# A change to a kernel

A Trainium2 kernel in raw Bass. Each change is traced through the code before it is run; then its result is given, and at the end why.

## The inputs

From the reference program:

~~~python
kernel_name = 'mk_gnn_ffn_d1_gnn_r32_3e41f7'
~~~

The reference program's inputs, by name, type and shape:

~~~text
x: float32 [50000, 256]
src: int32 [50000]
dst: int32 [50000]
L0_gnn_W1: float32 [256, 256]
L0_gnn_b1: float32 [256]
L0_gnn_W2: float32 [256, 256]
L0_gnn_b2: float32 [256]
L0_ffn_W_fx: float32 [256, 512]
L0_ffn_b_fx: float32 [512]
L0_ffn_W_x: float32 [256, 512]
L0_ffn_b_x: float32 [512]
L0_ffn_W_slice: float32 [64, 64]
L0_ffn_b_slice: float32 [64]
L0_ffn_W_q: float32 [64, 64]
L0_ffn_W_k: float32 [64, 64]
L0_ffn_W_v: float32 [64, 64]
L0_ffn_W_out: float32 [512, 256]
L0_ffn_b_out: float32 [256]
L0_ffn_temperature: float32 [1, 8, 1, 1]
~~~

## The kernel

This version passes the check below. Parts that the changes do not touch are left out, as marked.

~~~python
from contextlib import ExitStack
import concourse.bass as bass
from concourse import mybir
F32 = mybir.dt.float32
F32R = mybir.dt.float32r
BF16 = mybir.dt.bfloat16
I32 = mybir.dt.int32
ACT = mybir.ActivationFunctionType
ALU = mybir.AluOpType
AX = mybir.AxisListType
P = 128
D = 256
KD = D // P
SLOTS = 4
GROUP = P * SLOTS
HEADS = 8
HD = 64
SL = 64
HS = HEADS * SL
CH = HS // P
# ... lines 21 to 26 stand in the diff
    step = GROUP * 2
    return (n + step - 1) // step * step
def wait(engine, semaphore, value):
    if isinstance(value, int) and value <= 0:
        return
    engine.wait_ge(semaphore, value)
def carry(engine, passed):
    engine.sem_inc(passed, 1)
def loop(engine, m, group):
    for b in range(RING):
        group(0, b)
    if m.iters > 3:
        with engine.Fori(1, m.iters - 2) as it:
            for b in range(RING):
                group(it, b)
    for it in range(max(1, m.iters - 2), m.iters):
        for b in range(RING if it < m.iters - 1 else m.last):
# ... lines 44 to 46 left out
def ring_wait(engine, semaphores, it, b, increment, uses_back=0):
    wait(engine, semaphores[b], increment * (it + 1 - uses_back))
def shifted_group(m, it, b, by):
    if isinstance(it, int) and RING * it + b + by >= m.ng:
        return None
    return it + (b + by) // RING, (b + by) % RING
def edge_group(dram, g):
    view = dram[0:dram.shape[0] // GROUP * GROUP, :].rearrange("(g j p) d -> g p j d", p=P, j=SLOTS)
    return view[bass.ds(g, 1), :, :, :].rearrange("g p j d -> p (g j) d")
def grouped(dram, width):
    return dram[0:dram.shape[0] // GROUP * GROUP, :].rearrange(
        "(g p j) d -> g p (j d)", p=P, j=SLOTS)
def one_group(view, g, width):
    return view[bass.ds(g, 1), :, :].rearrange("g p (j d) -> p (g j) d", d=width)
# ... lines 61 to 70 left out
def count_degrees(nc, m):
# ... lines 72 to 75 left out
    with ExitStack() as ctx:
        sb = lambda n, s, d=F32: ctx.enter_context(nc.sbuf_tensor(n, s, d))
        sem = lambda n: ctx.enter_context(nc.semaphore(n))
# ... lines 79 to 92 left out
        before, ones = sb("before", [P, P]), sb("ones", [P, P])
# ... lines 94 to 96 left out
        dst_in, prev_in, rows_in, zeroed = sem("dst_in"), sem("prev_in"), sem("rows_in"), sem("zeroed")
# ... lines 98 to 104 left out
        def _(sp):
            sp.dma_start(m.dst_i[:, :], m.dst_cols).then_inc(dst_in, 16)
            sp.dma_start(prev_i[:, :], m.prev_cols).then_inc(prev_in, 16)
            sp.dma_start(m.src_i[:, :], m.src_cols).then_inc(rows_in, 16)
            sp.dma_start(m.b1[:, :], m.b1_dram.partition_broadcast(P)).then_inc(rows_in, 16)
            sp.dma_start(m.b2[:, :], m.b2_dram.partition_broadcast(P)).then_inc(rows_in, 16)
            sp.dma_start(m.b_out[:, :], m.b_out_dram.partition_broadcast(P)).then_inc(rows_in, 16)
            sp.wait_ge(zeroed, 1)
            for table in m.table:
                sp.dma_start(table[m.np:m.np + GROUP, :].rearrange("(p j) d -> p (j d)", j=SLOTS),
                             zeros[:, :]).then_inc(rows_in, 16)
            sp.wait_ge(rows_in, 96)
        @block.gpsimd
        def _(pool):
# ... lines 119 to 143 left out
            def group(it, b):
# ... lines 145 to 151 left out
                pool.tensor_copy(lo_now[:, b % 2, :], lo_f[:, bass.ds(g * SLOTS, SLOTS)]).then_inc(lo_copied, 1)
# ... lines 153 to 160 left out
        def _(dve):
# ... lines 162 to 174 left out
            dve.tensor_scalar(hi_f[:, :], hi_i[:, :], float(-(nt // 2)), None, ALU.add).then_inc(digits, 1)
            dve.wait_ge(digits, 2)
            dve.wait_ge(consts, 2)
            def group(it, b):
                g = RING * it + b
                for j in range(SLOTS):
                    t = g * SLOTS + j
                    wait(dve, counted, t - ring_tiles + 1)
                    dve.tensor_scalar(hot_hi[:, b * SLOTS + j, :], iota_hi[:, :], hi_f[:, bass.ds(t, 1)], None,
# ... lines 184 to 189 left out
            def link(done):
                links[0] += 1
                done.then_inc(linked, 1)
# ... lines 193 to 198 left out
            dve.tensor_scalar(degree[:, :], counts[:, :], 1.0, 1e-12, ALU.add, ALU.max).then_inc(degree_ok, 1)
# ... lines 200 to 250 left out
def transform(nc, m, conv):
# ... lines 252 to 254 left out
    with ExitStack() as ctx:
        sb = lambda n, s, d=F32: ctx.enter_context(nc.sbuf_tensor(f"{n}{conv}", s, d))
        new_semaphore = cleared_semaphores(nc, ctx)
        sem = lambda n: new_semaphore(f"{n}{conv}")
# ... lines 259 to 266 left out
        mean_var = sb("mean_var", [P, 2, SLOTS, 2])
# ... lines 268 to 274 left out
        if conv == 0:
            base = sb("base_now", [P, RING, SLOTS, D])
            scale, shift = sb("scale", [P, RING, SLOTS]), sb("shift", [P, RING, SLOTS])
            scale_ok, scaled, base_ok = sem("scale_ok"), sem("scaled"), sem("base_ok")
            base_stored = [sem(f"base_stored{b}_") for b in range(RING)]
        else:
            row_now = sb("row_now", [P, RING, SLOTS], I32)
            squares = sb("squares", [P, D])
            found_in = [sem(f"found_in{b}_") for b in range(RING)]
            row_ok, made_safe, squared = sem("row_ok"), sem("made_safe"), sem("squared")
        w_in, w_split = sem("w_in"), sem("w_split")
        rows_in = [sem(f"rows_in{b}_") for b in range(RING)]
        stored = [sem(f"stored{b}_") for b in range(RING)]
        stats_ok, mean_ok, var_ok, cent_ok = sem("stats_ok"), sem("mean_ok"), sem("var_ok"), sem("cent_ok")
# ... lines 289 to 296 left out
        def _(sp):
            sp.dma_start(w[:, :, :], weights.rearrange("(k p) n -> p k n", p=P)).then_inc(w_in, 16)
            ahead = RING + conv
            def load(g, b):
# ... lines 301 to 304 left out
                sp.dma_start(rows[:, b, :, :], one_group(source, g, D)).then_inc(rows_in[b], 16)
# ... lines 306 to 323 left out
        def _(dve):
# ... lines 325 to 329 left out
            def rest_of(it, b, h):
# ... lines 331 to 333 left out
                dve.tensor_tensor(lo[:, k, :, :, :], turned[:, k, :, :, :], hi[:, k, :, :, :].bitcast(F32),
                                  ALU.subtract).then_inc(lo_ok, 1)
            def row_factor(it, b):
                g, c = RING * it + b, b % 2
                wait(dve, out_ok, 2 * (g - 3))
                dve.tensor_tensor(factor[:, b, :], inverse[:, c, :], m.dinv[:, bass.ds(g * SLOTS, SLOTS)],
                                  ALU.mult).then_inc(factor_ok, 1)
# ... lines 341 to 411 left out
        def _(pool):
# ... lines 413 to 421 left out
            def group(it, b):
# ... lines 423 to 426 left out
                for j in range(SLOTS):
                    pool.indirect_dma_start(
                        out=rows[:, b, j, :], out_offset=None, in_=m.table[0],
                        in_offset=bass.IndirectOffsetOnAxis(ap=row_now[:, b, j:j + 1], axis=0), compute_op=ALU.add
# ... lines 431 to 433 left out
        def _(act):
# ... lines 435 to 437 left out
            def sum_squares(it, b, h):
                g, c = RING * it + b, b % 2
                for j in (2 * h, 2 * h + 1):
                    act.wait_ge(cent_ok, SLOTS * g + j + 1)
                    wait(act, squared, SLOTS * g + j)
                    act.activation(squares[:, :], cent[:, c, j, :], ACT.Square,
                                   accum_out=var[:, c, j:j + 1]).then_inc(squared, 1)
# ... lines 445 to 447 left out
            def make_base(it, b):
                act.wait_ge(scale_ok, 2 * (RING * it + b + 1))
                ring_wait(act, base_stored, it, b, 16, uses_back=1)
                for j in range(SLOTS):
                    act.activation(base[:, b, j, :], rows[:, b, j, :], ACT.Identity,
                                   bias=shift[:, b, j:j + 1], scale=scale[:, b, j:j + 1]).then_inc(scaled, 1)
# ... lines 454 to 458 left out
            def scale_product(it, b, h):
# ... lines 460 to 464 left out
                for j in (2 * h, 2 * h + 1):
                    done = act.activation(out[:, b, j, :], product[:, place(b, h), j % 2, :], ACT.Copy,
                                          scale=factor[:, b, j:j + 1])
# ... lines 468 to 498 left out
        def _(pe):
            pe.wait_ge(w_split, 2)
            def turn(it, b, h):
# ... lines 502 to 504 left out
                for i in range(2):
                    for c in range(KD):
                        done = pe.transpose(turned[:, place(b, h), i, c, :],
                                            cent[:, b % 2, 2 * h + i, c * P:(c + 1) * P], m.ident[:, :])
                done.then_inc(turned_ok, 1)
            def multiply(it, b, h):
# ... lines 511 to 513 left out
                for i in range(2):
# ... lines 515 to 519 left out
                    for c in range(KD):
                        done = pe.matmul(product[:, k, i, :], lo[:, k, i, c, :], w_hi[:, c, :],
# ... lines 522 to 538 left out
def sum_sorted_edges(nc, m, conv):
    messages, table = m.messages[conv], m.table[conv]
    with ExitStack() as ctx:
        sb = lambda n, s, d=F32: ctx.enter_context(nc.sbuf_tensor(f"s_{n}{conv}", s, d))
        new_semaphore = cleared_semaphores(nc, ctx)
        sem = lambda n: new_semaphore(f"s_{n}{conv}")
# ... lines 545 to 550 left out
        total = [ctx.enter_context(nc.psum_tensor(f"s_total{i}_{conv}", [P, D], F32)) for i in range(SLOTS)]
# ... lines 552 to 554 left out
        src_ok, same_ok, total_ok, merged_ok = (sem(n) for n in ("src_ok", "same_ok", "total_ok", "merged_ok"))
        block = ctx.enter_context(nc.Block())
        @block.sync
        def _(sp):
# ... lines 559 to 562 left out
            def group(it, b):
# ... lines 564 to 568 left out
                sp.dma_start(edge_group(table, g), merged[:, b, :, :]).then_inc(stored[b], 16)
# ... lines 570 to 575 left out
        def _(dve):
            def sources(it, b):
                ring_wait(dve, gathered, it, b, 64, uses_back=1)
                dve.tensor_copy(src_now[:, b, :], m.src_i[:, bass.ds((RING * it + b) * SLOTS, SLOTS)]
                                ).then_inc(src_ok, 1)
            def group(it, b):
# ... lines 582 to 585 left out
                ring_wait(dve, row_in, it, b, 16)
                wait(dve, total_ok, SLOTS * (g - 1))
# ... lines 588 to 596 left out
        def _(pool):
            def group(it, b):
                g = RING * it + b
                pool.wait_ge(src_ok, g + 1)
                wait(pool, total_ok, SLOTS * (g - RING + 1))
                carry(pool, m.pool_passed)
                for j in range(SLOTS):
                    pool.indirect_dma_start(
                        out=got[:, b, j, :], out_offset=None, in_=messages,
                        in_offset=bass.IndirectOffsetOnAxis(ap=src_now[:, b, j:j + 1], axis=0)
# ... lines 607 to 609 left out
        def _(pe):
            def own(it, b, j):
                g = RING * it + b
                t = g * SLOTS + j
                if j == 0:
                    ring_wait(pe, gathered, it, b, 64)
# ... lines 616 to 618 left out
                done = pe.matmul(total[j][:, :], same[:, b % 2, j, :], got[:, b, j, :], start=True, stop=first)
                if first:
                    done.then_inc(total_ok, 1)
            def carried(it, b, j):
# ... lines 623 to 627 left out
                pe.matmul(total[j][:, :], same_as_last[:, b % 2, j, :], before, start=False, stop=True
                          ).then_inc(total_ok, 1)
# ... lines 630 to 641 left out
        def _(act):
            def group(it, b):
                ring_wait(act, stored, it, b, 16, uses_back=1)
                for j in range(SLOTS):
                    t = (RING * it + b) * SLOTS + j
                    act.wait_ge(total_ok, t + 1)
                    act.activation(merged[:, b, j, :], total[j][:, :], ACT.Copy).then_inc(merged_ok, 1)
            loop(act, m, group)
def sum_any_edges(nc, m, conv):
    first_block = [0, 1, 3, 6]
    messages, table = m.messages[conv], m.table[conv]
    table_rows = grouped(table, D)
    with ExitStack() as ctx:
        sb = lambda n, s, d=F32: ctx.enter_context(nc.sbuf_tensor(f"{n}{conv}", s, d))
        new_semaphore = cleared_semaphores(nc, ctx)
        sem = lambda n: new_semaphore(f"{n}{conv}")
# ... lines 658 to 669 left out
        total = ctx.enter_context(nc.psum_tensor(f"total{conv}", [P, 2, SLOTS, D], F32))
# ... lines 671 to 675 left out
        total_ok, merged_ok, zeroed, cleared = sem("total_ok"), sem("merged_ok"), sem("any_zeroed"), sem("cleared")
# ... lines 677 to 698 left out
        def _(dve):
            def pair(i, b):
# ... lines 701 to 705 left out
                wait(dve, total_ok, 2 * (g - 1))
# ... lines 707 to 712 left out
                for q in range(SLOTS):
                    dve.scalar_tensor_tensor(
# ... lines 715 to 717 left out
                        accum_out=n_before[:, b, q:q + 1]).then_inc(before_ok, 1)
# ... lines 719 to 724 left out
                dve.tensor_tensor(moved[:, b, :], not_owner[:, b, :], to_spare[:, b, :], ALU.mult
# ... lines 726 to 728 left out
                dve.tensor_tensor(target[:, b, :], moved[:, b, :], m.dst_f[:, cols], ALU.add
# ... lines 730 to 732 left out
        def _(pool):
            pool.memset(zeros[:, :, :], 0.0).then_inc(zeroed, 1)
            def gather(g, b):
                pool.wait_ge(src_ok, g + 1)
                wait(pool, total_ok, 2 * (g - 1))
                carry(pool, m.pool_passed)
                for q in range(SLOTS):
                    pool.indirect_dma_start(
                        out=got[:, b, q, :], out_offset=None, in_=messages,
                        in_offset=bass.IndirectOffsetOnAxis(ap=src_now[:, b, q:q + 1], axis=0)
                    ).then_inc(gathered[b], 16)
            def scatter(i, b):
# ... lines 745 to 749 left out
                for q in range(SLOTS):
                    pool.indirect_dma_start(
                        out=table, out_offset=bass.IndirectOffsetOnAxis(ap=target[:, b, q:q + 1], axis=0),
                        in_=merged[:, b, q, :], in_offset=None, compute_op=ALU.add
# ... lines 754 to 765 left out
        def _(pe):
            def pair(i, b):
# ... lines 768 to 770 left out
                for h in range(2):
                    wait(pe, merged_ok, 2 * (g - 2) + h + 1)
                    for owner in (2 * h, 2 * h + 1):
                        for q in range(owner, SLOTS):
                            done = pe.matmul(total[:, b, owner, :],
                                             same[:, b, first_block[q] + owner, :], got[:, b, q, :],
                                             start=q == owner, stop=q == SLOTS - 1)
                    done.then_inc(total_ok, 1)
            pairs(pe, pair)
        @block.scalar
        def _(act):
            def pair(i, b):
                g = i * 2 + b
                wait(act, added[b], 64 * i)
                for h in range(2):
                    act.wait_ge(total_ok, 2 * g + h + 1)
                    act.activation(merged[:, b, 2 * h:2 * h + 2, :], total[:, b, 2 * h:2 * h + 2, :],
                                   ACT.Copy).then_inc(merged_ok, 1)
            pairs(act, pair)
def prepare_attention(nc, m):
    with ExitStack() as ctx:
        sb = lambda n, s, d=F32: ctx.enter_context(nc.sbuf_tensor(n, s, d))
        sem = lambda n: ctx.enter_context(nc.semaphore(n))
        wx_t = sb("wx_t", [HD, HEADS, D])
        w_slice = sb("w_slice", [HD, SL])
        bx_t = sb("bx_t", [HD, HEADS])
        b_slice = sb("b_slice", [1, SL])
        temp, clipped, inv_temp = sb("temp", [P, HEADS]), sb("clipped", [P, HEADS]), sb("inv_temp", [P, HEADS])
        bias0, bias = sb("bias0", [1, HS]), sb("bias", [1, HS])
        rest1, rest2 = sb("rest1", [1, HS]), sb("rest2", [1, HS])
        parts = sb("parts", [1, 3, HS], BF16)
        folded = ctx.enter_context(nc.psum_tensor("folded", [P, KD, HS], F32))
        bias_ps = ctx.enter_context(nc.psum_tensor("bias_ps", [1, HS], F32))
# ... lines 804 to 817 left out
        def _(pool):
            pool.memset(m.ones3[:, :], 1.0).then_inc(m.const_ok, 1)
            pool.memset(m.y[:, :, :, D:D + 2], 1.0).then_inc(m.const_ok, 1)
            pool.memset(m.half[:, :], -0.5).then_inc(m.const_ok, 1)
            pool.wait_ge(m.const_ok, 3)
        @block.tensor
        def _(pe):
            pe.wait_ge(inputs_in, 80)
            for c in range(KD):
                for h in range(HEADS):
                    pe.matmul(folded[:, c, h * SL:(h + 1) * SL], wx_t[:, h, c * P:(c + 1) * P],
                              w_slice[:, :], start=True, stop=True)
            for h in range(HEADS):
                done = pe.matmul(bias_ps[:, h * SL:(h + 1) * SL], bx_t[:, h:h + 1], w_slice[:, :],
                                 start=True, stop=True)
            done.then_inc(projected, 1)
        @block.vector
        def _(dve):
# ... lines 836 to 841 left out
            for c in range(KD):
                dve.tensor_tensor(m.w_logit[:, c, :].rearrange("p (h s) -> p h s", h=HEADS),
                                  folded[:, c, :].rearrange("p (h s) -> p h s", h=HEADS),
                                  inv_temp[:, :, None].to_broadcast([P, HEADS, SL]), ALU.mult
                                  ).then_inc(projected, 1)
            heads = lambda a: a[:, :].rearrange("p (h s) -> p h s", h=HEADS)
            dve.tensor_tensor(heads(bias0), heads(bias_ps),
                              b_slice[:, None, :].to_broadcast([1, HEADS, SL]), ALU.add).then_inc(step, 1)
            dve.wait_ge(step, 3)
            dve.tensor_tensor(heads(bias), heads(bias0),
                              inv_temp[0:1, :, None].to_broadcast([1, HEADS, SL]), ALU.mult).then_inc(step, 1)
            dve.wait_ge(step, 4)
            dve.tensor_copy(parts[:, 0, :], bias[:, :]).then_inc(step, 1)
            dve.wait_ge(step, 5)
            dve.tensor_tensor(rest1[:, :], bias[:, :], parts[:, 0, :], ALU.subtract).then_inc(step, 1)
            dve.wait_ge(step, 6)
            dve.tensor_copy(parts[:, 1, :], rest1[:, :]).then_inc(step, 1)
            dve.wait_ge(step, 7)
            dve.tensor_tensor(rest2[:, :], rest1[:, :], parts[:, 1, :], ALU.subtract).then_inc(step, 1)
            dve.wait_ge(step, 8)
            dve.tensor_copy(parts[:, 2, :], rest2[:, :]).then_inc(step, 1)
            dve.wait_ge(projected, 3)
            dve.tensor_copy(m.w_hi[:, :, :], m.w_logit[:, :, :]).then_inc(projected, 1)
            dve.wait_ge(projected, 4)
            dve.tensor_tensor(m.w_lo[:, :, :], m.w_logit[:, :, :], m.w_hi[:, :, :].bitcast(F32), ALU.subtract
                              ).then_inc(projected, 1)
            dve.wait_ge(projected, 5)
def attend_tokens(nc, m):
    last_rows = (m.n - (m.ng - 1) * GROUP) // SLOTS
    message_rows, base_rows = grouped(m.messages[1], D), grouped(m.base, D)
    x1_dram, weights_dram = grouped(m.x1, D), grouped(m.slice_weights, HS)
    with ExitStack() as ctx:
        sb = lambda n, s, d=F32: ctx.enter_context(nc.sbuf_tensor(n, s, d))
        sem = lambda n: ctx.enter_context(nc.semaphore(n))
# ... lines 876 to 891 stand in the diff
        rows_in = [sem(f"a_rows_in{b}") for b in range(RING)]
# ... lines 893 to 906 stand in the diff
                    step(it, b, j)
            loop(engine, m, group)
        def tile_before(it, b, j, by):
            k = b * SLOTS + j - by
            return (it, k // SLOTS, k % SLOTS) if k >= 0 else (it - 1, RING - 1, SLOTS + k)
        number = lambda it, b, j: (RING * it + b) * SLOTS + j
# ... lines 913 to 919 stand in the diff
            def group(it, b):
                g = RING * it + b
                sp.wait_ge(x1_ok, SLOTS * (g + 1))
                sp.dma_start(one_group(x1_dram, g, D), x1[:, b % 2, :, :]).then_inc(x1_stored[b % 2], 16)
                later = shifted_group(m, it, b, RING - 1)
                if later is not None:
                    load(g + RING - 1, later[1])
                sp.wait_ge(weights_ok, SLOTS * (g + 1))
                sp.dma_start(one_group(weights_dram, g, HS), weights[:, b, :, :]).then_inc(w_stored[b], 16)
            for g in range(RING - 1):
                load(g, g)
            loop(sp, m, group)
            for b in range(2):
                sp.wait_ge(x1_stored[b], 8 * m.ng)
            for b in range(RING):
                sp.wait_ge(w_stored[b], 16 * slot_uses(m, b))
        @block.scalar
        def _(act):
            def copy_turned(t, par):
# ... lines 939 to 952 stand in the diff
        @block.gpsimd
        def _(pool):
            def find(it, b, j):
# ... lines 956 to 974 stand in the diff
                pool.tensor_tensor(rstd[:, b % 2, two], var[:, b % 2, two], m.half[:, :], ALU.pow
                                   ).then_inc(rstd_ok, 1)
            def normalise(it, b, j):
                t = number(it, b, j)
                pool.wait_ge(inv_ok, t + 1)
                wait(pool, tokens_ok, t - SLOTS * RING + 1)
                if j == 0:
                    ring_wait(pool, w_stored, it, b, 16, uses_back=1)
                pool.tensor_tensor(heads(weights[:, b, j, :]), heads(expd[:, j % 2, :]),
                                   per_head(inv_total[:, j % 2, :]), ALU.mult).then_inc(weights_ok, 1)
            def step(it, b, j):
                t = number(it, b, j)
                nxt, far = shifted_group(m, it, b, 1), shifted_group(m, it, b, 2)
                if 1 <= j < 3 and nxt is not None:
# ... lines 989 to 1003 stand in the diff
            normalise(m.iters - 1, m.last - 1, SLOTS - 1)
        @block.vector
        def _(dve):
            def rows_of(it, b):
                ring_wait(dve, found_in, it, b, 64, uses_back=1)
                dve.tensor_copy(row_now[:, b, :], m.node_row[:, bass.ds((RING * it + b) * SLOTS, SLOTS)]
                                ).then_inc(row_ok, 1)
            def residual_half(it, b, half):
# ... lines 1012 to 1020 stand in the diff
                for j in tiles:
                    dve.wait_ge(x1_ok, g * SLOTS + j + 1)
                    dve.bn_stats(stats[:, c, j, :], x1[:, c, j, :]).then_inc(stats_ok, 1)
                for j in tiles:
                    dve.wait_ge(stats_ok, g * SLOTS + j + 1)
                    carry(dve, m.dve_passed)
                    dve.bn_aggr(mean_var[:, c, j, :], stats[:, c, j, :]).then_inc(mean_ok, 1)
                dve.wait_ge(mean_ok, g * SLOTS + 2 * half + 2)
# ... lines 1029 to 1042 stand in the diff
                dve.tensor_tensor(y_lo[:, par, :, :], turned[par][:, :, :], y_hi[:, par, :, :].bitcast(F32),
# ... lines 1044 to 1050 stand in the diff
            def step(it, b, j):
                t = number(it, b, j)
                nxt, far = shifted_group(m, it, b, 1), shifted_group(m, it, b, 3)
# ... lines 1054 to 1060 stand in the diff
                if 1 <= j < 3 and nxt is not None:
                    residual_half(*nxt, j - 1)
# ... lines 1063 to 1079 stand in the diff
        @block.tensor
        def _(pe):
            def turn(it, b, j):
                t = number(it, b, j)
                pe.wait_ge(y_ok, t + 1)
                wait(pe, lo_ok, t - 1)
                for c in range(KD):
# ... lines 1087 to 1093 stand in the diff
                    pe.matmul(logits[par][:, :], y_hi[:, par, c, :], m.w_hi[:, c, :], start=False, stop=False)
                    pe.matmul(logits[par][:, :], y_hi[:, par, c, :], m.w_lo[:, c, :], start=False, stop=False)
                pe.wait_ge(lo_ok, t + 1)
                for c in range(KD):
                    done = pe.matmul(logits[par][:, :], y_lo[:, par, c, :], m.w_hi[:, c, :],
                                     start=False, stop=c == KD - 1)
                done.then_inc(logits_ok, 1)
            def add_tokens(it, b, j):
                t = number(it, b, j)
                pe.wait_ge(weights_ok, t + 1)
                at = t if isinstance(t, int) else None
                rows = last_rows if at is not None and at >= m.nt - SLOTS else P
                for c in range(CH):
                    done = pe.matmul(m.tokens[c][:, :], weights[0:rows, b, j, c * P:(c + 1) * P],
                                     m.y[0:rows, b % 2, j, 0:D + 1], start=at == 0, stop=at == m.nt - 1)
                done.then_inc(tokens_ok, 1)
            def step(it, b, j):
# ... lines 1111 to 1113 left out
                if at is None or at < m.nt - 2:
                    turn(*((it, b, j + 2) if j + 2 < SLOTS else (*shifted_group(m, it, b, 1), j + 2 - SLOTS)))
                if at is None or at >= 2:
# ... lines 1117 to 1122 left out
def mix_tokens(nc, m):
    with ExitStack() as ctx:
        sb = lambda n, s, d=F32: ctx.enter_context(nc.sbuf_tensor(n, s, d))
        sem = lambda n: ctx.enter_context(nc.semaphore(n))
        ps = lambda n, s: ctx.enter_context(nc.psum_tensor(n, s, F32))
        w_fx, b_fx = sb("w_fx", [P, KD, HEADS * HD]), sb("b_fx", [1, HEADS * HD])
        w_q, w_k, w_v = sb("w_q", [HD, HD]), sb("w_k", [HD, HD]), sb("w_v", [HD, HD])
        w_out = sb("w_out", [HD, HEADS, D])
        safe, inv = sb("m_safe", [P, CH]), sb("m_inv", [P, CH])
        mean_y = sb("mean_y", [P, CH, D + 1])
        mean_t, share = sb("mean_t", [P, KD, HS]), sb("share", [1, HS])
        token_t = sb("token_t", [HD, HS])
        q_t, k_t, v = sb("q_t", [HD, HS]), sb("k_t", [HD, HS]), sb("v", [SL, HS])
        top, total, inv_total = sb("m_top", [SL, HEADS]), sb("m_total", [SL, HEADS]), sb("m_inv_total", [SL, HEADS])
        shifted, expd, probs, probs_t = (sb(n, [SL, HS]) for n in ("m_shifted", "m_expd", "probs", "probs_t"))
        out_t = sb("out_t", [HD, HEADS, P])
        bank = [ps(f"mix{i}", [P, HS]) for i in range(4)]
        inputs_in, zero_ok, step, made = sem("m_inputs_in"), sem("m_zero_ok"), sem("m_step"), sem("m_made")
        exp_ok = sem("m_exp_ok")
        block = ctx.enter_context(nc.Block())
        heads = lambda a: a.rearrange("p (h s) -> p h s", h=HEADS)
        per_head = lambda a: a[:, :, None].to_broadcast([SL, HEADS, SL])
        head = lambda h: slice(h * SL, (h + 1) * SL)
# ... lines 1146 to 1156 left out
        def _(pe):
            pe.wait_ge(inputs_in, 96)
            pe.wait_ge(step, 6)
            for c in range(CH):
                for k in range(KD):
                    pe.transpose(bank[k][:, c * P:(c + 1) * P], mean_y[:, c, k * P:(k + 1) * P], m.ident[:, :])
                done = pe.transpose(bank[2][0:1, c * P:(c + 1) * P], mean_y[:, c, D:D + 1], m.ident[:, :])
            done.then_inc(made, 1)
            pe.wait_ge(step, 9)
            for h in range(HEADS):
# ... lines 1167 to 1169 left out
                done = pe.matmul(bank[3][0:HD, head(h)], b_fx[:, head(h)], share[:, head(h)],
                                 start=False, stop=True)
            done.then_inc(made, 1)
# ... lines 1173 to 1175 left out
            for h in range(HEADS):
                done = pe.matmul(bank[2][0:SL, head(h)], token_t[:, head(h)], w_v[:, :], start=True, stop=True)
            done.then_inc(made, 1)
            pe.wait_ge(step, 13)
            for h in range(HEADS):
                done = pe.matmul(bank[3][0:SL, head(h)], q_t[:, head(h)], k_t[:, head(h)], start=True, stop=True)
            done.then_inc(made, 1)
            pe.wait_ge(step, 18)
            for h in range(HEADS):
                done = pe.transpose(bank[0][0:SL, head(h)], probs[:, head(h)], m.ident[0:SL, 0:SL])
            done.then_inc(made, 1)
            pe.wait_ge(step, 19)
            for h in range(HEADS):
                done = pe.matmul(bank[1][0:HD, head(h)], v[:, head(h)], probs_t[:, head(h)], start=True, stop=True)
            done.then_inc(made, 1)
            pe.wait_ge(step, 21)
            for c in range(CH):
                half = slice(c % 2 * D, (c % 2 + 1) * D)
                pe.matmul(bank[2 + c // 2][:, half], out_t[:, 2 * c, :], w_out[:, 2 * c, :], start=True, stop=False)
                done = pe.matmul(bank[2 + c // 2][:, half], out_t[:, 2 * c + 1, :], w_out[:, 2 * c + 1, :],
                                 start=False, stop=True)
            done.then_inc(made, 1)
        @block.scalar
        def _(act):
            act.wait_ge(step, 15)
            act.activation(expd[:, :], shifted[:, :], ACT.Exp, scale=float(HD) ** -0.5).then_inc(exp_ok, 1)
        @block.vector
        def _(dve):
            for c in range(CH):
                last = dve.tensor_scalar(safe[:, c:c + 1], m.tokens[c][:, D:D + 1], TOKEN_EPS, None, ALU.add)
# ... lines 1206 to 1209 left out
            for c in range(CH):
                dve.tensor_scalar(mean_y[:, c, :], m.tokens[c][:, :], inv[:, c:c + 1], None, ALU.mult
# ... lines 1212 to 1222 left out
            dve.tensor_reduce(top[:, :], heads(bank[3][0:SL, :]), AX.X, ALU.max).then_inc(step, 1)
            dve.wait_ge(step, 14)
            dve.tensor_tensor(heads(shifted[:, :]), heads(bank[3][0:SL, :]), per_head(top[:, :]),
                              ALU.subtract).then_inc(step, 1)
            dve.wait_ge(exp_ok, 1)
            dve.tensor_reduce(total[:, :], heads(expd[:, :]), AX.X, ALU.add).then_inc(step, 1)
            dve.wait_ge(step, 16)
            dve.reciprocal(inv_total[:, :], total[:, :]).then_inc(step, 1)
            dve.wait_ge(step, 17)
            dve.tensor_tensor(heads(probs[:, :]), heads(expd[:, :]), per_head(inv_total[:, :]),
                              ALU.mult).then_inc(step, 1)
            dve.wait_ge(made, 5)
            dve.tensor_copy(probs_t[:, :], bank[0][0:SL, :]).then_inc(step, 1)
            dve.wait_ge(made, 6)
            dve.wait_ge(zero_ok, 1)
            outs = bank[1][0:HD, :].rearrange("p (c a s) -> p c a s", a=2, s=SL)
            slots = out_t[:, :, :].rearrange("p (c a) s -> p c a s", a=2)
            for a in range(2):
                dve.tensor_copy(slots[:, :, a, a * SL:(a + 1) * SL], outs[:, :, a, :]).then_inc(step, 1)
# ... lines 1242 to 1246 left out
def write_output(nc, m):
    weights_dram, x1_dram, out_dram = grouped(m.slice_weights, HS), grouped(m.x1, D), grouped(m.out, D)
    with ExitStack() as ctx:
        sb = lambda n, s, d=F32: ctx.enter_context(nc.sbuf_tensor(n, s, d))
        sem = lambda n: ctx.enter_context(nc.semaphore(n))
        weights = sb("o_weights", [P, RING, SLOTS, HS])
        x1, out = (sb(n, [P, RING, SLOTS, D]) for n in ("o_x1", "o_out"))
# ... lines 1254 to 1256 left out
        turned = [ctx.enter_context(nc.psum_tensor(f"o_turned{i}", [P, CH, P], F32)) for i in range(2)]
        product = [ctx.enter_context(nc.psum_tensor(f"o_product{i}", [P, D], F32)) for i in range(2)]
        rows_in = [sem(f"o_rows_in{b}") for b in range(RING)]
# ... lines 1260 to 1269 left out
        def _(sp):
            def load(g, b):
                wait(sp, turned_ok, SLOTS * (g - RING + 1))
                wait(sp, base_ok, SLOTS * (g - RING + 1))
                sp.dma_start(weights[:, b, :, :], one_group(weights_dram, g, HS)).then_inc(rows_in[b], 16)
                sp.dma_start(x1[:, b, :, :], one_group(x1_dram, g, D)).then_inc(rows_in[b], 16)
# ... lines 1276 to 1288 left out
        def _(pe):
            pe.wait_ge(split, 2)
            def multiply(t, par):
# ... lines 1292 to 1297 left out
                for c in range(CH):
                    done = pe.matmul(product[par][:, :], lo[:, par, c, :], mixed_hi[:, c, :],
                                     start=False, stop=c == CH - 1)
                done.then_inc(product_ok, 1)
            def step(it, b, j, t):
                if j == 0:
                    ring_wait(pe, rows_in, it, b, 32)
                wait(pe, lo_ok, t - 1)
                for c in range(CH):
                    done = pe.transpose(turned[j % 2][:, c, :], weights[:, b, j, c * P:(c + 1) * P], m.ident[:, :])
                done.then_inc(turned_ok, 1)
# ... lines 1309 to 1320 left out
        def _(pool):
            def step(it, b, j, t):
                if j == 0:
                    ring_wait(pool, rows_in, it, b, 32)
                    wait(pool, out_ok, t - SLOTS)
                pool.tensor_tensor(base[:, b % 2, j, :], x1[:, b, j, :], m.b_out[:, :], ALU.add).then_inc(base_ok, 1)
            steps(pool, step)
        @block.vector
        def _(dve):
# ... lines 1330 to 1333 left out
            def finish(it, b, j, t):
                if j == 0:
                    ring_wait(dve, stored, it, b, 16, uses_back=1)
# ... lines 1337 to 1340 left out
            def step(it, b, j, t):
                dve.wait_ge(hi_ok, t + 1)
                wait(dve, product_ok, t - 1)
                dve.tensor_tensor(lo[:, j % 2, :, :], turned[j % 2][:, :, :], hi[:, j % 2, :, :].bitcast(F32),
                                  ALU.subtract).then_inc(lo_ok, 1)
# ... lines 1346 to 1354 left out
def gnn_and_slice_attention(nc, ins, out, n):
# ... lines 1356 to 1371 left out
    m.table = [dram(f"table{c}", m.np + GROUP, D) for c in range(2)]
    m.base = dram("base", m.np, D)
    m.x1 = dram("x1", m.np, D)
    m.slice_weights = dram("slice_weights", m.np, HS)
    with ExitStack() as ctx:
        sb = lambda name, s, d=F32: ctx.enter_context(nc.sbuf_tensor(name, s, d))
        m.ident = sb("ident", [P, P])
        m.earlier = sb("earlier", [P, GROUP])
# ... lines 1380 to 1388 left out
        m.half = sb("half", [P, 2])
        m.mixed = sb("mixed", [P, CH, D])
        m.const_ok, m.pool_passed, m.dve_passed = (
            ctx.enter_context(nc.semaphore(name)) for name in ("const_ok", "pool_passed", "dve_passed"))
# ... lines 1393 to 1398 left out
        m.tokens = [ctx.enter_context(nc.psum_tensor(f"tokens{c}", [P, D + 1], F32)) for c in range(CH)]
# ... lines 1400 to 1439 left out
~~~

## The check

Each version is built for the chip and then run in the instruction-level simulator with its race detector on. The run must end, and the outputs must be finite and agree with the reference within bounds. A version can fail by a data race, a semaphore race, a deadlock, NaN or inf, wrong values, a read of memory that it has not written, or a refusal by the build. The simulator fills memory that was never written with NaN and refuses most reads of bytes that still belong to an earlier tile. The race detector takes semaphore waits and drains, with what follows from them, as order. Queue order serves between TensorE's matmuls and transposes, except in the row-tile case below; on another engine it does not order a compute instruction's write after an earlier compute instruction's read, whatever the distance. It also counts as data races, when nothing orders them, two engines on one PSUM bank and 32-partition quadrant, reads included; two matmuls from different row tiles of one tiling mode into one bank and quadrant; and two Pool instructions in which different Q7 cores both read or both write the same 16 partitions, the cores being counted from each operand's start partition. A wait on an engine's compute instruction covers its earlier compute instructions. Most reads of SBUF or PSUM bytes last written under another tensor's name are refused, padding included.

## Change 1, to the kernel above

~~~diff
--- before.py
+++ after.py
@@ -21,6 +21,7 @@
 LN_EPS = 1e-5
 TOKEN_EPS = 1e-5
 RING = 4
+WIDE = 4
 class Model:
     pass
 def padded(n):
@@ -876,16 +877,16 @@
         ps = lambda n, s: ctx.enter_context(nc.psum_tensor(n, s, F32))
         message = sb("message", [P, RING, SLOTS, D])
         base = sb("a_base", [P, RING, SLOTS, D])
-        found = sb("a_found", [P, RING, SLOTS, D])
         row_now = sb("a_row_now", [P, RING, SLOTS], I32)
         x1 = sb("x1_now", [P, 2, SLOTS, D])
         stats = sb("a_stats", [P, 2, SLOTS, 6])
         mean_var = sb("a_mean_var", [P, 2, SLOTS, 2])
         var, rstd = sb("a_var", [P, 2, SLOTS]), sb("a_rstd", [P, 2, SLOTS])
         y_hi, y_lo = sb("y_hi", [P, 2, KD, P], F32R), sb("y_lo", [P, 2, KD, P], F32R)
-        shifted = sb("shifted", [P, 2, HS])
+        mean_shift = sb("a_mean_shift", [P, 2, SLOTS])
+        shifted = sb("shifted", [P, 2, WIDE * SL])
         expd = sb("expd", [P, 2, HS])
-        top, total, inv_total = sb("top", [P, 2, HEADS]), sb("total", [P, 2, HEADS]), sb("inv_total", [P, 2, HEADS])
+        neg_top, total, inv_total = sb("neg_top", [P, 2, HEADS]), sb("total", [P, 2, HEADS]), sb("inv_total", [P, 2, HEADS])
         weights = sb("weights", [P, RING, SLOTS, HS])
         turned = [ps(f"y_turned{i}", [P, KD, P]) for i in range(2)]
         logits = [ps(f"logits{i}", [P, HS]) for i in range(2)]
@@ -893,14 +894,15 @@
         found_in = [sem(f"a_found_in{b}") for b in range(RING)]
         x1_stored = [sem(f"x1_stored{b}") for b in range(2)]
         w_stored = [sem(f"w_stored{b}") for b in range(RING)]
-        row_ok, both_ok, x1_ok, stats_ok, mean_ok, var_ok, rstd_ok, y_ok = (
-            sem("a_" + n) for n in ("row_ok", "both_ok", "x1_ok", "stats_ok", "mean_ok", "var_ok", "rstd_ok", "y_ok"))
+        row_ok, x1_ok, stats_ok, mean_ok, var_ok, rstd_ok, mean_shift_ok, y_ok = (
+            sem("a_" + n) for n in ("row_ok", "x1_ok", "stats_ok", "mean_ok", "var_ok", "rstd_ok", "mean_shift_ok",
+                                    "y_ok"))
         turned_ok, hi_ok, lo_ok, logits_ok, top_ok, shifted_ok, exp_ok, total_ok, inv_ok, weights_ok, tokens_ok = (
             sem("a_" + n) for n in ("turned_ok", "hi_ok", "lo_ok", "logits_ok", "top_ok", "shifted_ok", "exp_ok",
                                     "total_ok", "inv_ok", "weights_ok", "tokens_ok"))
         block = ctx.enter_context(nc.Block())
-        heads = lambda a: a.rearrange("p (h s) -> p h s", h=HEADS)
-        per_head = lambda a: a[:, :, None].to_broadcast([P, HEADS, SL])
+        heads = lambda a: a.rearrange("p (h s) -> p h s", s=SL)
+        per_head = lambda a: a[:, :, None].to_broadcast([P, a.shape[1], SL])
         def steps(engine, step):
             def group(it, b):
                 for j in range(SLOTS):
@@ -913,7 +915,6 @@
         @block.sync
         def _(sp):
             def load(g, b):
-                wait(sp, both_ok, SLOTS * (g - RING + 1))
                 wait(sp, x1_ok, SLOTS * (g - RING + 1))
                 sp.dma_start(message[:, b, :, :], one_group(message_rows, g, D)).then_inc(rows_in[b], 16)
                 sp.dma_start(base[:, b, :, :], one_group(base_rows, g, D)).then_inc(rows_in[b], 16)
@@ -939,14 +940,32 @@
                 act.wait_ge(turned_ok, t + 1)
                 wait(act, logits_ok, t - 1)
                 act.activation(y_hi[:, par, :, :], turned[par][:, :, :], ACT.Copy).then_inc(hi_ok, 1)
+            def y_half(it, b, half):
+                g, c = RING * it + b, b % 2
+                act.wait_ge(mean_shift_ok, 2 * g + half + 1)
+                if half == 0:
+                    wait(act, tokens_ok, SLOTS * (g - 1))
+                for j in (2 * half, 2 * half + 1):
+                    act.activation(m.y[:, c, j, 0:D], x1[:, c, j, :], ACT.Identity,
+                                   bias=mean_shift[:, c, j:j + 1], scale=rstd[:, c, j:j + 1]).then_inc(y_ok, 1)
             def step(it, b, j):
                 t = number(it, b, j)
+                nxt = shifted_group(m, it, b, 1)
+                if j >= 2 and nxt is not None:
+                    y_half(*nxt, j - 2)
                 if not (isinstance(t, int) and t >= m.nt - 2):
                     copy_turned(t + 2, j % 2)
+                act.wait_ge(top_ok, t + 1)
+                wait(act, inv_ok, t - 1)
+                wait(act, weights_ok, t - 1)
+                for h in range(WIDE, HEADS):
+                    act.activation(expd[:, j % 2, h * SL:(h + 1) * SL], logits[j % 2][:, h * SL:(h + 1) * SL],
+                                   ACT.Exp, bias=neg_top[:, j % 2, h:h + 1],
+                                   accum_out=total[:, j % 2, h:h + 1])
                 act.wait_ge(shifted_ok, t + 1)
-                wait(act, total_ok, t - 1)
-                wait(act, weights_ok, t - 1)
-                act.activation(expd[:, j % 2, :], shifted[:, j % 2, :], ACT.Exp).then_inc(exp_ok, 1)
+                act.activation(expd[:, j % 2, 0:WIDE * SL], shifted[:, j % 2, :], ACT.Exp).then_inc(exp_ok, 1)
+            for half in range(2):
+                y_half(0, 0, half)
             copy_turned(0, 0)
             copy_turned(1, 1)
             steps(act, step)
@@ -956,19 +975,12 @@
                 g = RING * it + b
                 if j == 0:
                     pool.wait_ge(row_ok, g + 1)
-                    wait(pool, both_ok, SLOTS * (g - RING + 1))
+                    ring_wait(pool, rows_in, it, b, 32)
                     carry(pool, m.pool_passed)
                 pool.indirect_dma_start(
-                    out=found[:, b, j, :], out_offset=None, in_=m.table[1],
-                    in_offset=bass.IndirectOffsetOnAxis(ap=row_now[:, b, j:j + 1], axis=0)
+                    out=message[:, b, j, :], out_offset=None, in_=m.table[1],
+                    in_offset=bass.IndirectOffsetOnAxis(ap=row_now[:, b, j:j + 1], axis=0), compute_op=ALU.add
                 ).then_inc(found_in[b], 16)
-            def add_half(it, b, half):
-                if half == 0:
-                    ring_wait(pool, rows_in, it, b, 32)
-                    ring_wait(pool, found_in, it, b, 64)
-                for j in (2 * half, 2 * half + 1):
-                    pool.tensor_tensor(message[:, b, j, :], message[:, b, j, :], found[:, b, j, :], ALU.add
-                                       ).then_inc(both_ok, 1)
             def rstd_half(it, b, half):
                 pool.wait_ge(var_ok, (RING * it + b) * 2 + half + 1)
                 two = slice(2 * half, 2 * half + 2)
@@ -989,15 +1001,11 @@
                     rstd_half(*nxt, j - 1)
                 if far is not None:
                     find(*far, j)
-                if j < 2 and nxt is not None:
-                    add_half(*nxt, j)
                 if not (isinstance(t, int) and t == 0):
                     normalise(*tile_before(it, b, j, 1))
             for b in range(2):
                 for j in range(SLOTS):
                     find(0, b, j)
-            for half in range(2):
-                add_half(0, 0, half)
             for half in range(2):
                 rstd_half(0, 0, half)
             steps(pool, step)
@@ -1012,9 +1020,10 @@
                 g, c = RING * it + b, b % 2
                 if half == 0:
                     wait(dve, x1_stored[c], 16 * (RING // 2 * it + b // 2))
+                    wait(dve, y_ok, SLOTS * (g - 1))
+                    ring_wait(dve, found_in, it, b, 64)
                 tiles = (2 * half, 2 * half + 1)
                 for j in tiles:
-                    dve.wait_ge(both_ok, g * SLOTS + j + 1)
                     dve.scalar_tensor_tensor(x1[:, c, j, :], message[:, b, j, :],
                                              m.dinv[:, bass.ds(g * SLOTS + j, 1)], base[:, b, j, :],
                                              ALU.mult, ALU.add).then_inc(x1_ok, 1)
@@ -1029,14 +1038,12 @@
                 two = slice(2 * half, 2 * half + 2)
                 dve.tensor_scalar(var[:, c, two], mean_var[:, c, two, 1], LN_EPS, None, ALU.add
                                   ).then_inc(var_ok, 1)
-            def y_half(it, b, half):
+            def mean_shift_half(it, b, half):
                 g, c = RING * it + b, b % 2
                 dve.wait_ge(rstd_ok, 2 * g + half + 1)
-                if half == 0:
-                    wait(dve, tokens_ok, SLOTS * (g - 1))
-                for j in (2 * half, 2 * half + 1):
-                    dve.tensor_scalar(m.y[:, c, j, 0:D], x1[:, c, j, :], mean_var[:, c, j, 0:1],
-                                      rstd[:, c, j:j + 1], ALU.subtract, ALU.mult).then_inc(y_ok, 1)
+                two = slice(2 * half, 2 * half + 2)
+                dve.scalar_tensor_tensor(mean_shift[:, c, two], mean_var[:, c, two, 0], -1.0, rstd[:, c, two],
+                                         ALU.mult, ALU.mult).then_inc(mean_shift_ok, 1)
             def rest_of(t, par):
                 dve.wait_ge(hi_ok, t + 1)
                 wait(dve, logits_ok, t - 1)
@@ -1044,7 +1051,8 @@
                                   ALU.subtract).then_inc(lo_ok, 1)
             def sums(t, par):
                 dve.wait_ge(exp_ok, t + 1)
-                dve.tensor_reduce(total[:, par, :], heads(expd[:, par, :]), AX.X, ALU.add).then_inc(total_ok, 1)
+                dve.tensor_reduce(total[:, par, 0:WIDE], heads(expd[:, par, 0:WIDE * SL]), AX.X, ALU.add
+                                  ).then_inc(total_ok, 1)
                 dve.wait_ge(total_ok, t + 1)
                 wait(dve, weights_ok, t - 1)
                 dve.reciprocal(inv_total[:, par, :], total[:, par, :]).then_inc(inv_ok, 1)
@@ -1054,7 +1062,7 @@
                 if j == 0 and far is not None:
                     rows_of(*far)
                 if j >= 2 and nxt is not None:
-                    y_half(*nxt, j - 2)
+                    mean_shift_half(*nxt, j - 2)
                 par = j % 2
                 if not (isinstance(t, int) and t == m.nt - 1):
                     rest_of(t + 1, 1 - par)
@@ -1063,17 +1071,18 @@
                 if not (isinstance(t, int) and t == 0):
                     sums(t - 1, 1 - par)
                 dve.wait_ge(logits_ok, t + 1)
-                dve.tensor_reduce(top[:, par, :], heads(logits[par][:, :]), AX.X, ALU.max).then_inc(top_ok, 1)
+                wait(dve, exp_ok, t - 1)
+                dve.tensor_reduce(neg_top[:, par, :], heads(logits[par][:, :]), AX.X, ALU.max, negate=True
+                                  ).then_inc(top_ok, 1)
                 dve.wait_ge(top_ok, t + 1)
-                wait(dve, exp_ok, t - 1)
-                dve.tensor_tensor(heads(shifted[:, par, :]), heads(logits[par][:, :]),
-                                  per_head(top[:, par, :]), ALU.subtract).then_inc(shifted_ok, 1)
+                dve.tensor_tensor(heads(shifted[:, par, :]), heads(logits[par][:, 0:WIDE * SL]),
+                                  per_head(neg_top[:, par, 0:WIDE]), ALU.add).then_inc(shifted_ok, 1)
             for b in range(3):
                 rows_of(0, b)
             for half in range(2):
                 residual_half(0, 0, half)
             for half in range(2):
-                y_half(0, 0, half)
+                mean_shift_half(0, 0, half)
             rest_of(0, 0)
             steps(dve, step)
             sums(m.nt - 1, 1)
@@ -1087,7 +1096,7 @@
                     done = pe.transpose(turned[j % 2][:, c, :], m.y[:, b % 2, j, c * P:(c + 1) * P], m.ident[:, :])
                 done.then_inc(turned_ok, 1)
             def project(t, par):
-                wait(pe, shifted_ok, t - 1)
+                wait(pe, exp_ok, t - 1)
                 pe.matmul(logits[par][:, :], m.ones3[:, :], m.bias_rows[:, :], start=True, stop=False)
                 pe.wait_ge(hi_ok, t + 1)
                 for c in range(KD):
~~~

### Trace

1. The hunks, in order.
- `WIDE = 4`: new constant; `WIDE * SL` = 256 columns.
- Allocation in `attend_tokens`: `found` goes, `mean_shift` [P,2,4] comes, `shifted` shrinks to [P,2,256], `top` becomes `neg_top`.
- Semaphores: `both_ok` goes, `mean_shift_ok` comes. `heads` splits by `s=SL`; `per_head` broadcasts over `a.shape[1]`.
- SP `load`: the wait on `both_ok` goes.
- ACT: new `y_half` writes `m.y` from `x1`, `mean_shift`, `rstd`. Four new Exp activations read PSUM `logits[j % 2]` columns 256 to 511 and write `expd` and `total` heads 4 to 7. The old Exp covers columns 0 to 255. The `total_ok` wait becomes `inv_ok`.
- Pool `find`: accumulates into `message`, waits on `rows_in`; `add_half` and its calls go (two hunks).
- DVE `residual_half`: waits on `y_ok` and `found_in` replace `both_ok`.
- DVE `y_half` becomes `mean_shift_half`; its `tokens_ok` wait moves to ACT.
- DVE `sums` reduces heads 0 to 3 only.
- DVE `step`: calls `mean_shift_half`; negated max; the `exp_ok` wait moves up; `shifted` is an add on columns 0 to 255.
- PE `project` waits on `exp_ok` in place of `shifted_ok`.

2. The accumulating gather. Does it start after the plain load of `message`? `ring_wait(pool, rows_in, it, b, 32)` asks for 32·(it+1): 32 for g=0, 64 for g=4 (it=1, b=0), each use being two loads of 16. `load(g+4)` waits `x1_ok >= 4(g+1)`, the DVE reads of group g, and these follow `ring_wait(dve, found_in, it, b, 64)`, all four gathers. The chain load, gather, read, next load is ordered, and `base` reaches DVE through it as well. An accumulating indirect DMA on Pool is SWDGE, and the four gathers name disjoint `j` slices. Closed.

3. Can the new `rows_in` wait deadlock? Pool at step (g, 0) runs `find(g+2)` and needs `load(g+2)`. SP issues it in group g−1, after `x1_ok >= 4g` and after its own earlier wait `weights_ok >= 4(g−1)`. Pool at step (g,0) has normalised tiles up to 4g−2, so `weights_ok` = 4g−1 suffices. `x1` of group g−1 was written in DVE group g−2. For g=0 the prologue loads groups 0, 1 and 2. No cycle arises here.

4. `x1`, `rstd`, `mean_shift` across the new reader. DVE overwrites `x1[:, c]` for group g after `y_ok >= 4(g−1)`, which is ACT's four writes of group g−2, same `c`. For g=2 the value is 4, all of group 0. `mean_shift` and `var` writes come later on DVE behind that wait, and Pool's `rstd` write follows `var_ok`. ACT's read follows `mean_shift_ok`, which follows `rstd_ok`. The value x1·rstd − mean·rstd equals the old formula. `m.y[:, c]` is overwritten after `tokens_ok >= 4(g−1)`, as before. `mean_shift` is written under its name before its first read, in the prologue.

5. Does ACT's `y_half` block progress? At step (g, 2) it needs `mean_shift_half(g+1, 0)`, the first item of DVE step t=4g+2. DVE step t−1 needs, among others, `logits_ok >= t`, `hi_ok >= t+1` and `exp_ok >= t−1`, which earlier ACT steps feed, directly or through PE. `turn` for tile t+2 = (g+1, 0) waits `y_ok >= t+3`, and `y_half` stands before `copy_turned(t + 2)`. With t=2, `y_half(1, 0)` lifts `y_ok` to 6, above the 5 required. The order of calls inside the PE step is partly left out. On the printed lines this closes.

6. `total`, `expd`, `neg_top`. ACT writes `total[:, par, 4:8]` for tile t after `inv_ok >= t−1`, the reciprocal of tile t−2, which follows that tile's reduce of `expd`. `weights_ok >= t−1` covers Pool's read of `expd`. DVE `sums` waits `exp_ok >= t+1`; the increment sits on the last ACT instruction of the step, and a wait on it covers the four earlier activations. DVE rewrites `neg_top[:, par]` and `shifted[:, par]` after `exp_ok >= t−1`. Heads 0 to 3 and 4 to 7 of `total` are disjoint bytes. All of these are ordered.

7. PE against the readers of `logits`. `project(t)` waits `exp_ok >= t−1`. That Exp of tile t−2 comes after the four PSUM reads on ACT and after `shifted_ok >= t−1`, so both engines' reads are over. The swap of semaphore is sound.

8. ACT against DVE on `logits[par]`. The tensor is [128, 512] fp32, 2048 bytes per partition, one whole bank over all four quadrants. Run tile t=0, par=0.
- DVE: `wait_ge(logits_ok, 1)`, the reduce reads the bank, `top_ok` becomes 1.
- DVE: `dve.wait_ge(top_ok, t + 1)` passes, then `dve.tensor_tensor(heads(shifted[:, par, :]), heads(logits[par][:, 0:WIDE * SL]), ...)` reads columns 0 to 255 and raises `shifted_ok`.
- ACT: `act.wait_ge(top_ok, t + 1)` passes on the same increment. `wait(act, inv_ok, -1)` and `wait(act, weights_ok, -1)` return without a wait. The four activations read `logits[0][:, 256:320]` through `[:, 448:512]`.

Does anything place these reads before or after the DVE read? `act.wait_ge(shifted_ok, t + 1)` stands after the loop over `h`, so it guards only the last Exp. ACT's earlier waits in the step are `turned_ok >= 3` and `logits_ok >= 1` in `copy_turned(2, 0)`. `turn` of tile 2 waits `y_ok >= 3` and `lo_ok >= 1`; `rest_of(0, 0)` precedes the step on DVE. None of these follows `shifted_ok` = 1. In the other direction, DVE waits on `exp_ok` for t−1, two tiles back, and in `sums` for t, one tile back. For a middle tile, t=9, ACT waits `inv_ok >= 8` and `weights_ok >= 8`, from `sums(7)` in DVE step 8, earlier than the add of step 9. The last tile has the same shape.

The Trainium skill, page "PSUM — Partial Sum Buffer", states that a ScalarE read and a VectorE read on one bank and quadrant collide even on disjoint columns. The check counts the same pair as a data race. Both reads are released by one increment of `top_ok` and remain unordered on every tile.

9. Operands. ACT may read PSUM; bias and scale are SBUF [P,1] fp32 pointers. The DVE add takes one PSUM input and one SBUF input, shapes [P,4,64] on all three. Whether `tensor_reduce` takes `negate`, the Trainium skill does not say, and the verdict does not rest on it. SBUF use falls, since `found` (16 KiB per partition) is removed.

10. Weighing. The DMA chain, the layer-norm move and the softmax buffers close, and no deadlock shows on the printed lines. The one open fault is step 8: ACT and DVE reading the bank of `logits[0]` with no order between them, present from tile 0 on every schedule. The forecast is a data race reported as a PSUM bank conflict.

Verdict before the run: it fails with a data race (chance of passing: 4 in 100).

### Result

The version failed with a data race.

~~~text
PsumBankConflict: PSUM bank conflict (core 0): Activation READ(logits0) and the earlier DVE READ(logits0) both use PSUM bank 6, partitions 0-31, and nothing orders them: the earlier instruction is DVE instruction #5325 and engine Activation is only synchronized with DVE instructions through #5324.
Prior Instruction I-10902 : DVE TensorTensor wait:S[a_top_ok]>=1 out=[dt.float32@shifted_set:[[512, 128], [1, 256]]] in=[dt.float32@logits0_set:[[512, 128], [1, 256]], dt.float32@neg_top_set:[[16, 128], [1, 4], [0, 64]]] op=AluOpType.add  update:S[a_shifted_ok]++1
Current Instruction I-9429 : ACT Activation wait:S[a_top_ok]>=1 out=[dt.float32@expd_set+256:[[1024, 128], [1, 64]], dt.float32@total_set+4:[[16, 128], [1, 1]]] in=[dt.float32@logits0_set+256:[[512, 128], [1, 64]], dt.float32@neg_top_set+4:[[16, 128], [1, 1]], 1, 0] func=ActivationFunctionType.Exp 
~~~

## Trying a fix

Step 8 found this fault. The earlier access is DVE's `TensorTensor`, #5325, on `logits0`; ACT's `Exp` at column 256 waits for `a_top_ok` 1, which covers DVE only through the reduce, #5324. Both use bank 6, so `shifted_ok` must come before the four activations.

~~~diff
--- before.py
+++ after.py
@@ -956,5 +956,5 @@
                 if not (isinstance(t, int) and t >= m.nt - 2):
                     copy_turned(t + 2, j % 2)
-                act.wait_ge(top_ok, t + 1)
+                act.wait_ge(shifted_ok, t + 1)
                 wait(act, inv_ok, t - 1)
                 wait(act, weights_ok, t - 1)
@@ -963,5 +963,4 @@
                                    ACT.Exp, bias=neg_top[:, j % 2, h:h + 1],
                                    accum_out=total[:, j % 2, h:h + 1])
-                act.wait_ge(shifted_ok, t + 1)
                 act.activation(expd[:, j % 2, 0:WIDE * SL], shifted[:, j % 2, :], ACT.Exp).then_inc(exp_ok, 1)
             for half in range(2):
~~~

`shifted_ok` at t+1 follows both DVE reads of the bank, and DVE itself waited for `top_ok`, so `neg_top` is ready too. The next write of the bank still waits for `exp_ok`. DVE's add for tile t needs only `exp_ok` of tile t−2 and, in `sums`, of tile t−1, so no cycle appears. The remaining risk is a second fault hidden behind the first, in the accumulating gather or the moved `y_half`, whose printed waits close. Chance of passing: 88 in 100.

The patched version passed the check.

The run confirms that no data race, deadlock or wrong value is left in the check; the patched version was not run on a chip. It cures the fault and keeps the change, giving up the overlap of the four PSUM reads with DVE's add for the same tile. DVE's add could wait for them instead, with a new increment. The forecast's "needs only `exp_ok`" is too narrow: `rest_of(t + 1, 1 - par)` before it also waits for ACT's `hi_ok`, and at j=1 `residual_half` waits for ACT's `y_ok`. ACT raises both counts in its prologue or in steps before tile t's, ahead of the moved wait, so they close no cycle.

## Why change 1 failed

The rule stands in the check and in the Trainium skill, page "PSUM — Partial Sum Buffer": two engines on one bank and quadrant collide, reads and disjoint columns included. In the kernel before the change ACT's Exp read only `shifted` in SBUF, and ACT never read `logits`. By that page a chip raises a collision error, and colliding reads mostly return wrong data, when the two overlap.

The trace in hindsight. Step 8 decided it: it named the pair of reads, the increment that released both and the misplaced wait. Step 5 rested on the partly left-out call order of the PE step. The patched version differs from the failing one only in ACT's `step`, so its pass settles in the simulator that doubt about deadlock, the doubt of step 9 about `negate=True`, and the accumulating gather of step 2. The trace named no second fault, and none showed.

To carry over. When a change gives an engine a new access to a PSUM bank and quadrant that another engine also reads or writes, check that every such access of the other engine is ordered against the new one, in either direction. A wait that covers only an earlier access of the other engine leaves its later ones free, and disjoint columns of one bank and quadrant give no protection.
